# A change to a kernel

A Trainium2 kernel in raw Bass. Each change is traced through the code before it is run; then its result is given, and at the end why.

## The inputs

From the reference program:

~~~python
kernel_name = 'mk_flamingo_gated_d1_seqx_r4_5f5b74'
~~~

The reference program's inputs, by name, type and shape:

~~~text
x: float32 [4, 512, 512]
ctx_2048: float32 [4, 1024, 512]
g_xattn: float32 [1]
g_ffn: float32 [1]
L0_xattn_Wq: float32 [512, 512]
L0_xattn_bq: float32 [512]
L0_xattn_Wkv: float32 [512, 1024]
L0_xattn_bkv: float32 [1024]
L0_xattn_Wp: float32 [512, 512]
L0_xattn_bp: float32 [512]
L0_ffn_w1: float32 [2048, 512]
L0_ffn_b1: float32 [2048]
L0_ffn_ln_g: float32 [2048]
L0_ffn_ln_b: float32 [2048]
L0_ffn_w2: float32 [512, 2048]
L0_ffn_b2: float32 [512]
~~~

## The kernel

This version passes the check below. Parts that the changes do not touch are left out, as marked.

~~~python
from contextlib import ExitStack
import numpy as np
import concourse.bass as bass
from concourse import mybir
F32 = mybir.dt.float32
BF16 = mybir.dt.bfloat16
FP16 = mybir.dt.float16
U16 = mybir.dt.uint16
U8 = mybir.dt.uint8
ALU = mybir.AluOpType
ACT = mybir.ActivationFunctionType
AX_X = mybir.AxisListType.X
RADD = bass.bass_isa.ReduceOp.add
P = 128
C = 512
CT = C // P
H = 16
D = C // H
ROWS = 4 * 512
KEYS = 4 * 1024
QT = ROWS // P
KT = KEYS // P
INNER = 2048
IT = INNER // P
EPS = 1e-5
QK_SCALE = float(np.float32(1.0) / np.float32(np.sqrt(D)))
ROUND = 1.5 * 2.0 ** 23
UP16S = 1536.0
LOG255 = float(np.log(255.0))
UNITS = H * QT
WIDTHS = (1536, 1536, 1024)
STARTS = (0, 1536, 3072)
WIDEST = max(WIDTHS)
NCH = len(WIDTHS)
def ds(start, size):
    return bass.ds(start, size)
def after(eng, sem, value):
    if not isinstance(value, int) or value > 0:
        eng.wait_ge(sem, value)
def pipelined(eng, total, unroll, lag, step):
    for g in range(total + lag):
        step(g, g % unroll)
def live(g, total):
    return not isinstance(g, int) or 0 <= g < total
def unit_head(g):
    return g >> 4
def heads(ap):
    return ap.rearrange("p (h d) -> p h d", d=D)
def part(parts, a):
    return parts[:, a * CT:(a + 1) * CT, :].rearrange("p k c -> p (k c)")
def per_head(ap):
    return ap.unsqueeze(2).to_broadcast([P, H, D])
class Core:
    def __init__(self, nc, stack, stage):
        self.nc, self.stack, self.stage = nc, stack, stage
    def sb(self, name, shape, dt):
        return self.stack.enter_context(self.nc.sbuf_tensor(f"{self.stage}_{name}", shape, dt))
    def ps(self, name, shape, dt):
        return self.stack.enter_context(self.nc.psum_tensor(f"{self.stage}_{name}", shape, dt))
    def sem(self, name):
        return self.stack.enter_context(self.nc.semaphore(f"{self.stage}_{name}"))
# ... lines 62 to 78 left out
def project_queries(nc, t, kept, next_loads):
    with ExitStack() as stack:
# ... lines 81 to 83 left out
        X_BUFS = 4
# ... lines 85 to 132 left out
        QPER = 6
        W_LAG = 2
        def store_queries(eng, i, stored):
            eng.wait_ge(q_kept, (i + 1) * QT // 4)
            part = slice(i * ROWS // 4, (i + 1) * ROWS // 4)
            for g in range(H // 4):
                eng.dma_start(t["q_ints"][4 * g:4 * g + 4, :, part].rearrange("h d r -> (h d) r"),
                              q_stage[:, g, part]).then_inc(stored, 16)
        with nc.Block() as block:
            @block.sync
            def _(sp):
                def load_x(g, s):
                    after(sp, xn_ready, g - X_BUFS + 1)
                    sp.dma_start(x_in[s][:, :], x_tiles[:, ds(g, 1), :]).then_inc(x_loaded[s], 16)
                def load_pieces(g, s):
                    after(sp, w_summed, 2 * (g - 1))
                    for w in range(2):
                        sp.dma_start(w_in[w][s][:, :], w_pieces[w][:, ds(g, 1), :]).then_inc(w_loaded[s], 16)
# ... lines 151 to 220 left out
            def _(pool):
                pool.memset(kept["ident32"][:, :], 0.0).then_inc(ident_math, 1)
                pool.wait_ge(ident_math, 1)
                pool.affine_select(out=kept["ident32"][:, :], in_=kept["ident32"][:, :], compare_op=ALU.not_equal,
                                   fill=1.0, base=0, pattern=[[-1, P]], channel_multiplier=1).then_inc(ident_math, 1)
                pool.wait_ge(ident_math, 2)
                pool.tensor_copy(kept["identb"][:, :], kept["ident32"][:, :])
                pool.tensor_copy(kept["ident16"][:, :], kept["ident32"][:, :]).then_inc(const, 1)
                for i in range(3):
                    store_queries(pool, i, q_stored)
                pool.wait_ge(total_ready, 1)
                pool.partition_all_reduce(total_all[:, :], total[:, :], P, RADD).then_inc(total_all_ready, 1)
            @block.vector
            def _(dve):
                dve.wait_ge(const, 1)
                dve.memset(eps[:, :], EPS).then_inc(const, 1)
                sq_tiles = sq[:, :].rearrange("p (h i) -> p h i", i=QT)
                def step(g, s):
# ... lines 239 to 243 left out
                    if live(g - 4, QT):
                        after(dve, q_ready, g - 3)
                        after(dve, q_math, done)
                        dve.tensor_tensor(raw[r][:, :], ps_q[r][:, :], bq[:, :], ALU.add).then_inc(q_math, 1)
                    if live(g, QT):
                        dve.wait_ge(x_now_loaded, loads)
# ... lines 250 to 274 left out
                    if live(g - 4, QT):
# ... lines 276 to 282 left out
                        after(dve, q_turned, g - 5)
                        dve.tensor_scalar(q_int[r][:, :], scaled[r][:, :], ROUND, -ROUND, ALU.add, ALU.add).then_inc(qint_ready, 1)
                pipelined(dve, QT, X_BUFS, 7, step)
                dve.wait_ge(qint_ready, QT)
                dve.tensor_scalar(kept["nsq"][:, :], sq[:, :], -1.0, None, ALU.mult)
                dve.wait_ge(w_summed, 2 * QT)
                dve.tensor_reduce(total[:, :], sums[:, :, :], AX_X, ALU.add).then_inc(total_ready, 1)
                dve.wait_ge(total_all_ready, 1)
                dve.tensor_scalar(kept["w_step"][:, :], total_all[:, :], 1.0 / (INNER * C), EPS, ALU.mult, ALU.max).then_inc(w_math, 1)
                dve.wait_ge(w_math, 1)
                dve.reciprocal(kept["w_scale"][:, :], kept["w_step"][:, :])
HEAD_AREA = (KEYS + ROWS) // 2
def key_area(area):
    return area[:, 0:KEYS // 2].bitcast(BF16)
def head_views(area):
    return (key_area(area)[0:3 * D, :], area[:, KEYS // 2:HEAD_AREA].bitcast(BF16)[0:3 * D, :])
IN_BUFS = 4
BLOCK = 512
KEY_BLOCKS = KEYS // BLOCK
def values_area(kept):
    return kept["w1T"][:, :, :].rearrange("p k n -> p (k n)").bitcast(F32)
def value_ints_area(kept):
    return kept["w2T"][:, 0:IT // 2, :].rearrange("p k c -> p (k c)")
def ctx_chunk_area(kept, slot):
    first = IT // 2 + 2 * slot
    return kept["w2T"][:, first:first + 2, :].rearrange("p k c -> p (k c)").bitcast(F32)
def tile_and_piece(t, g):
    ctx_tiles = t["ctx_2048"].rearrange("b (i p) c -> p (b i) c", p=P)
    w1_pieces = t["L0_ffn_w1"].rearrange("(i p) c -> p i c", p=P)
    w2_pieces = t["L0_ffn_w2"].rearrange("(i p) (j c) -> p i j c", p=P, c=C)
    piece = w2_pieces[:, g // 8, g % 8 // 2, :] if g % 2 else w1_pieces[:, g // 2, :]
    return ctx_tiles[:, g, :], piece
HEAD_PITCH = 3 * D
KEY_ROW = (H - 1) * HEAD_PITCH + P
def key_part(tile, a):
    return tile[:, 0:H * HEAD_PITCH].rearrange("p (h a d) -> p h a d", a=3, d=D)[:, :, a, :]
def project_keys_values(nc, t, kept, wk, bk, wv, bp, gates, weights_in, gates_in, ctx_in, ctx_loaded, w_in, w_loaded, k_first, q_first):
    with ExitStack() as stack:
        c = Core(nc, stack, "kv")
        PART_BUFS = 4
# ... lines 323 to 334 left out
        TERN_BUFS = 4
        tern = [c.sb(f"tern{i}", [P, C], BF16) for i in range(TERN_BUFS)]
        XB_BUFS = 4
# ... lines 338 to 368 left out
        NPER = 5
        K_STORES = 2
        PER_BLOCK = BLOCK // P
        STEPS = KT + 5
        XB_LOAD, XB_ADD, XB_STORE = 2, 4, 6
        x_tiles = t["x"].rearrange("b (i p) c -> p (b i) c", p=P)
        xb_tiles = t["xb"].rearrange("b (i p) c -> p (b i) c", p=P)
        def row_tile(g, first):
            i = (g - first) // 2
            return i if (g - first) % 2 == 0 and 0 <= i < QT else None
        with nc.Block() as block:
# ... lines 380 to 460 left out
                def round_weights(m):
                    n = m % IN_BUFS
                    act.wait_ge(w_loaded[n], 16 * (m // IN_BUFS + 1))
                    act.activation(w_in[n][:, :], w_in[n][:, :], ACT.Identity,
                                   bias=up_down[:, 0:1], scale=kept["w_scale"][:, m % 2:m % 2 + 1]).then_inc(w_upped, 1)
                    act.wait_ge(w_upped, m + 1)
                    after(act, tern_stored[m % TERN_BUFS], 16 * (m // TERN_BUFS))
                    act.activation(tern[m % TERN_BUFS][:, :], w_in[n][:, :], ACT.Sign, bias=up_down[:, 1:2]).then_inc(tern_ready, 1)
                def keep_values(j):
                    act.wait_ge(v_ready, j + 1)
                    act.activation(values[:, j * BLOCK:(j + 1) * BLOCK], ps_v[:, :], ACT.Identity,
                                   bias=kept["bv"][:, 0:1], scale=1.0).then_inc(v_kept, 1)
# ... lines 473 to 505 left out
            def _(pool):
# ... lines 507 to 520 left out
                def step(g):
                    if g == 3:
                        pool.wait_ge(gates_ready, 1)
                        pool.tensor_scalar(bp[:, :], bp[:, :], kept["gate_tanh"][:, 0:1], 0.0, ALU.mult, ALU.add).then_inc(gated_ready, 1)
                    i = row_tile(g, XB_ADD)
                    if i is not None:
                        pool.wait_ge(gated_ready, 1)
                        pool.wait_ge(xb_loaded[i % XB_BUFS], 16 * (i // XB_BUFS + 1))
                        pool.tensor_tensor(xb[i % XB_BUFS][:, :], xb[i % XB_BUFS][:, :], bp[:, :], ALU.add).then_inc(xb_ready, 1)
                    n = g - 3
                    if live(n, KT):
# ... lines 532 to 541 left out
            def _(dve):
# ... lines 543 to 547 left out
                def largest_values(j):
                    dve.wait_ge(v_kept, j + 1)
                    dve.tensor_reduce(v_mag[:, j:j + 1], values[:, j * BLOCK:(j + 1) * BLOCK], AX_X, ALU.max,
                                      apply_absolute_value=True).then_inc(v_math, 1)
                def step(g):
                    if live(g - 1, KT):
# ... lines 554 to 557 left out
                        after(dve, kv_math, done)
                        dve.tensor_tensor(raw[r][:, :], ps_k[r][:, :], bk[:, :], ALU.add).then_inc(kv_math, 1)
                        dve.wait_ge(kv_math, done + 1)
                        dve.tensor_reduce(small[r][:, 0, :], heads(raw[r][:, :]), AX_X, ALU.max,
# ... lines 562 to 569 left out
                    if live(n, KT):
                        dve.wait_ge(rounded, n + 1)
                        after(dve, rest_low_ready, 2 * n - 3)
                        dve.scalar_tensor_tensor(heads(kq[n % 2][:, :]), heads(norm[n % 2][:, :]), -ROUND, per_head(small[n % 2][:, 1, :]),
                                                 ALU.add, ALU.mult).then_inc(kq_ready, 1)
                    j = (g - 9) // PER_BLOCK
                    if g % PER_BLOCK == 1 and live(j, KEY_BLOCKS):
# ... lines 577 to 589 left out
def flat(tensor):
    return tensor[:, :, :].rearrange("p a b -> p (a b)")
def by_tile(ap):
    return ap.rearrange("p (k q) -> p k q", q=P)
def attend_and_finish(nc, t, kept, o_sum, den, wp, bp, head_area, stored):
    with ExitStack() as stack:
        c = Core(nc, stack, "att")
        S_BUFS = 3
        R_BUFS = 2
        T_BUFS = 2
        C_BUFS = 4
        PIECES = 2
        HALF = KT // 2
# ... lines 603 to 613 left out
        RING = 4
# ... lines 615 to 641 left out
        K_AT, Q_AT = (1, 4, 7, 10), (2, 5, 8)
        KQ_LOADS = 16 * (len(K_AT) + len(Q_AT))
        K_PIECE = KEYS // len(K_AT)
        GROUP_UNITS, GROUPS = 4 * QT, CT
        BLOCK_UNITS, FIRST_CHUNK, LOAD_AHEAD = CT + 1, 4, 6
        QUARTER = KEYS // 4
        SCALE_AT, INTS_AT, TURN_AT = 46, 46, 9
        CHUNKS = KEY_BLOCKS * CT
        W1_AT, W2_HIGH_AT, W2_LOW_AT = 190, 222, 238
        C_LAG, V_FIRST = 2, 2
        V_LAG, O_LAG = 5, 4
        UNROLL = 2 * QT
        WP_AT, WP_SCALE = 196, (206, 208, 210, 212)
        EARLY_LOADS, EARLY_TILES = (242, 243), 4
        EARLY_PE = {(247, 0): (0, None), (248, 0): (0, 0), (248, 2): (0, 1), (249, 0): (0, 2), (249, 2): (0, 3),
                    (250, 2): (1, None), (252, 0): (1, 0), (252, 2): (1, 1), (253, 0): (1, 2), (253, 2): (1, 3)}
        def chunk_of(g):
            n = g % GROUP_UNITS - FIRST_CHUNK
            j, k = n // BLOCK_UNITS, n % BLOCK_UNITS
            group = g // GROUP_UNITS + 1
            return (group, j, k) if group < GROUPS and 0 <= j < KEY_BLOCKS and k < CT else None
        def chunk_index(group, j, k):
            return (group - 1) * CHUNKS + j * CT + k
        def block_index(group, j):
            return (group - 1) * KEY_BLOCKS + j
        PAIRS = QT // 2
        HALVES = 2
        FF_HALF = INNER // HALVES
        TURN_BUFS = 4
        ROW_BUFS = 4
        NINE = 9
        X_BUFS = 4
        power = c.sb("power", [P, 2], F32)
# ... lines 675 to 691 left out
        dev = c.sb("dev", [P, QT], F32)
        dev_mean = c.sb("dev_mean", [P, QT], F32)
        rstd_2 = c.sb("rstd_2", [P, QT], F32)
# ... lines 695 to 734 left out
        dev_ready = c.sem("dev_ready")
        dev_mean_ready = c.sem("dev_mean_ready")
        rstd_2_ready = c.sem("rstd_2_ready")
# ... lines 738 to 749 left out
        early, late = head_areas
# ... lines 751 to 769 left out
        def mixed_bank(i):
            return ps_v[:, :] if i < 2 else scores[0][:, FF_HALF:WIDEST]
        x_tiles = t["xb"].rearrange("b (i p) c -> p (b i) c", p=P)
        out_tiles = t["out"].rearrange("b (i p) c -> p (b i) c", p=P)
        def slot(i):
            return o_sum[:, i * C:(i + 1) * C]
        def pair_of(r):
            return (2 * r, 2 * r + 1) if 0 <= r < PAIRS else ()
        def both(tensor, r):
            return tensor[:, 2 * r:2 * r + 2]
        LAST, APART = PAIRS - 1, 2 * PAIRS - 5
        def out_bank(i):
            return ps_v if i >= APART and i % 2 else ps_o
        with nc.Block() as block:
            @block.sync
            def _(sp):
                def load_head(h, at):
                    slot = h % 2
                    if at == K_AT[0]:
                        after(sp, scores_ready, (h - 1) * QT * NCH)
                    if at in K_AT:
                        rows = slice(K_AT.index(at) * K_PIECE, (K_AT.index(at) + 1) * K_PIECE)
                        sp.dma_start_transpose(key_area(head_areas[slot])[:, rows].rearrange("p (a q) -> p a q", a=1),
                                               t["k_rows"][rows, h * HEAD_PITCH:h * HEAD_PITCH + P]).then_inc(kq_loaded[slot], 16)
                    if at in Q_AT:
                        part = Q_AT.index(at)
                        sp.dma_start(q_head[slot][part * D:(part + 1) * D, :], t["q_ints"][h, :, :]).then_inc(kq_loaded[slot], 16)
                def load_chunk(group, j, k):
                    n = chunk_index(group, j, k)
                    after(sp, chunk_done, n - RING + 1)
                    sp.dma_start(ctx_chunk[n % RING], t["ctx_T"][j, :, k, :]).then_inc(chunk_loaded[n % RING], 16)
                def turn_values(h):
                    sp.wait_ge(ints_ready, 4 * (h // 4 + 1))
                    after(sp, pv_ready, (h - 1) * QT)
                    sp.dma_start_transpose(v_head[h % 2][:, :].rearrange("p (k d) -> p k d", d=D),
                                           value_ints[h % 4 * D:(h % 4 + 1) * D, :]).then_inc(v_turned[h % 2], 16)
                def turn_weights(n, sem_of):
                    j, i = n // 2 % 4, n // 8
                    out = kept["w2T"][:, j * CT:(j + 1) * CT, i * P:(i + 1) * P] if n % 2 else kept["w1T"][:, :, n // 2 * P:(n // 2 + 1) * P]
                    sp.dma_start_transpose(out, t["terns"][n, :, :]).then_inc(sem_of, 16)
                def load_x(i):
                    if i < QT:
                        after(sp, x_ready, i - X_BUFS + 1)
                        sp.dma_start(x_in[i % X_BUFS], x_tiles[:, i, :]).then_inc(x_loaded[i % X_BUFS], 16)
# ... lines 814 to 818 left out
                for g in range(UNITS):
# ... lines 820 to 831 left out
                    if g >= W2_HIGH_AT and (g - W2_HIGH_AT) % 2 == 0 and (g - W2_HIGH_AT) // 2 < len(w2_high):
                        sp.wait_ge(chunk_done, (GROUPS - 1) * CHUNKS)
                        turn_weights(w2_high[(g - W2_HIGH_AT) // 2], w_turned)
                    if g >= W2_LOW_AT and (g - W2_LOW_AT) % 2 == 0 and (g - W2_LOW_AT) // 2 < len(w2_low):
                        sp.wait_ge(v_turned[(H - 1) % 2], 16 * H // 2)
                        turn_weights(w2_low[(g - W2_LOW_AT) // 2], w_turned)
# ... lines 838 to 871 left out
            def _(pe):
                def keep_clock(unit, slot, at, times):
                    spare = scores[unit % 2][:, WIDTHS[2]:WIDEST]
                    for _ in range(times):
                        pe.matmul(spare, q_head[slot][:, at:at + P], k_head[slot][:, 0:C], start=True, stop=True)
                def value_chunk(group, j, k):
                    n = chunk_index(group, j, k)
                    pe.wait_ge(chunk_loaded[n % RING], 16 * (n // RING + 1))
                    if k == 0:
                        after(pe, block_kept, block_index(group, j))
                    pe.matmul(ps_v[:, :], wp[:, k, group * P:(group + 1) * P], ctx_chunk[n % RING],
                              start=(k == 0), stop=(k == CT - 1)).then_inc(chunk_done, 1)
                def weigh(r):
                    h = r // QT
                    if r % QT == 0:
                        pe.wait_ge(v_turned[h % 2], 16 * (h // 2 + 1))
                    pe.wait_ge(probs_ready, r * PIECES + PIECES)
                    after(pe, o_kept, r)
                    for k in range(KT):
                        last = pe.matmul(ps_o[:, 0:D], probsT[r % C_BUFS][:, k, :],
                                         v_head[h % 2][:, k * D:(k + 1) * D], start=(k == 0), stop=(k == KT - 1))
                    last.then_inc(pv_ready, 1)
                def turn_out(i):
                    pe.wait_ge(out_scaled, i + 1)
                    after(pe, out_kept, i)
                    after(pe, x_ready, min(i, 2))
                    for k in range(CT):
                        last = pe.transpose(ps_in[:, k, :], out_now[i % 2][:, k * P:(k + 1) * P], kept["ident32"][:, :])
                    last.then_inc(out_turned, 1)
                def project(i, first=0, stop=CT):
                    if first == 0:
                        if i == 0:
                            pe.wait_ge(wp_ready, CT)
                        pe.wait_ge(out_kept, i + 1)
                        after(pe, x_ready, i)
                    for k in range(first, stop):
                        last = pe.matmul(mixed_bank(i), outT[:, k, :], wp[:, k, :], start=(k == 0), stop=(k == CT - 1))
                    if stop == CT:
                        last.then_inc(proj_ready, 1)
                def early_work(i, k):
                    if k is None:
                        turn_out(i)
                    else:
                        project(i, k, k + 1)
                def step(g, s):
                    slot, at = s // QT, (s % QT) * P
                    if live(g, UNITS) and s % QT == 0:
                        after(pe, kq_loaded[slot], ((g >> 5) + slot) * KQ_LOADS)
                    for j in range(NCH):
                        if live(g, UNITS):
# ... lines 922 to 926 left out
                            last.then_inc(scores_ready, 1)
                        if j == 0 and live(g, UNITS) and chunk_of(g):
                            value_chunk(*chunk_of(g))
                        elif j == 0 and live(g, UNITS):
                            if (g, j) in EARLY_PE:
                                early_work(*EARLY_PE[g, j])
                            elif live(g - V_LAG, UNITS):
                                keep_clock(g - 1, slot, at, 3)
                        if j == 1 and live(g - V_LAG, UNITS):
                            weigh(g - V_LAG)
                        if j == 2 and live(g - V_LAG, UNITS):
                            if (g, j) in EARLY_PE:
                                early_work(*EARLY_PE[g, j])
                            else:
                                keep_clock(g, slot, at, 3)
                for g in range(UNITS):
                    step(g, g % UNROLL)
                def turn_ints(i):
                    pe.wait_ge(upped_1_ready, i + 1)
                    pe.wait_ge(parts_ready, i // 2 + 1)
                    after(pe, ints_kept, i)
                    for k in range(CT):
                        pe.transpose(ps_n[:, k, :], upped_1[i % 2][:, k * P:(k + 1) * P], kept["ident16"][:, :])
                    pe.transpose(ps_n[0:NINE, CT, :].bitcast(BF16), inv_parts[i // 2 % 2][:, i % 2, :],
                                 kept["identb"][:, :]).then_inc(ints_turned, 1)
# ... lines 952 to 964 left out
                def sum_weights():
                    pe.wait_ge(o_kept, UNITS)
                    for k in range(IT):
                        last = pe.matmul(ps_o[0:P // 2, :], ones[:, 0:P // 2], kept["w2T"][:, k, :], start=(k == 0), stop=(k == IT - 1))
                    last.then_inc(sums_ready, 1)
                def second_product(i):
                    pe.wait_ge(sum_math, 3)
                    pe.wait_ge(ints_2_turned[i % TURN_BUFS], 16 * (i // TURN_BUFS + 1))
                    bank = out_bank(i)
                    if i == APART:
                        pe.wait_ge(out_kept, QT)
                    else:
                        after(pe, result_ready, i if i < APART else i - 1)
                    pe.matmul(bank[:, :], less[:, :], sum_parts, start=True, stop=False)
                    for k in range(IT):
                        last = pe.matmul(bank[:, :], turned[i % TURN_BUFS][:, k, :], kept["w2T"][:, k, :], start=False, stop=(k == IT - 1))
                    last.then_inc(out_ready, 1)
# ... lines 982 to 985 left out
                for r in range(1, PAIRS + 3):
                    mixed, fed, done = pair_of(r), pair_of(r - 1), pair_of(r - 3)
                    if mixed and done:
                        first_product(fed[0])
                        project(mixed[0])
                        turn_out(mixed[1])
                        second_product(done[0])
                        project(mixed[1])
                        first_product(fed[1])
                        second_product(done[1])
                    else:
                        for i in range(2):
                            if mixed and (i or r == 1):
                                turn_out(mixed[i])
                            if r == 1:
                                weigh(UNITS - 4 + 2 * i)
                            if fed:
                                first_product(fed[i])
                            if mixed:
                                project(mixed[i])
# ... lines 1006 to 1017 left out
            def _(act):
                def keep_values(group, j):
                    act.wait_ge(chunk_done, chunk_index(group, j, CT - 1) + 1)
                    if j == 0:
                        act.wait_ge(ints_ready, 4 * group)
                    act.activation(values[:, j * BLOCK:(j + 1) * BLOCK], ps_v[:, :], ACT.Identity,
                                   bias=kept["bv"][:, group:group + 1], scale=1.0).then_inc(block_kept, 1)
                def quantise_values(group, i):
                    cols = slice(i * QUARTER, (i + 1) * QUARTER)
                    if i == 0:
                        after(act, scale_math, 3 * group)
                        if group:
                            for slot in range(2):
                                act.wait_ge(v_turned[slot], 16 * 2 * group)
                    act.activation(values[:, cols], values[:, cols], ACT.Identity,
                                   bias=round_up[:, 0:1], scale=kept["v_inv"][:, group:group + 1]).then_inc(v_upped, 1)
                    act.wait_ge(v_upped, 4 * group + i + 1)
                    act.activation(value_ints[:, cols], values[:, cols], ACT.Copy, bias=-ROUND).then_inc(ints_ready, 1)
                def keep_heads(r):
                    act.wait_ge(pv_ready, r + 1)
                    act.copy(o_sum[:, (r % QT) * C + (r // QT) * D:(r % QT) * C + (r // QT + 1) * D],
                             ps_o[:, 0:D]).then_inc(o_kept, 1)
                def exponentials(g):
                    u = g % S_BUFS
                    act.wait_ge(row_ready, g + 1)
                    if live(g - R_BUFS, UNITS):
                        act.wait_ge(pairs_turned[g % T_BUFS], (g // T_BUFS) * 16)
                    act.activation(pairs[g % R_BUFS][:, :].bitcast(U8).rearrange("p (c two) -> p two c", two=2),
                                   scaled[u][:, :].rearrange("p (two c) -> p two c", two=2), ACT.Exp,
                                   bias=bias_row[:, u:u + 1], scale=-1.0, accum_out=den[:, g:g + 1]).then_inc(pairs_ready, 1)
                def scale_weights(k):
                    if k == 0:
                        act.wait_ge(wp_loaded, 16)
                        act.wait_ge(scale_math, 3 * (GROUPS - 1))
                    act.activation(wp[:, k, :], wp[:, k, :], ACT.Copy, scale=kept["sv"][:, k:k + 1]).then_inc(wp_ready, 1)
                def keep_out(i):
                    act.wait_ge(out_turned, i + 1)
                    after(act, proj_ready, i)
                    act.copy(outT, ps_in).then_inc(out_kept, 1)
                def silu(i):
                    if i == 0:
                        act.wait_ge(pairs_ready, UNITS)
                    after(act, upped_2_ready, i - ROW_BUFS + 1)
                    for half in range(HALVES):
                        act.wait_ge(h_ready, HALVES * i + half + 1)
                        act.activation(rows[i % ROW_BUFS][:, half * FF_HALF:(half + 1) * FF_HALF], ps_h[half], ACT.Silu,
                                       scale=step_1[:, i:i + 1]).then_inc(silu_ready, 1)
                def gelu(i):
                    act.wait_ge(silu_ready, HALVES * (i + 1))
                    act.activation(rows[i % ROW_BUFS], rows[i % ROW_BUFS], ACT.Gelu,
                                   accum_out=h_sum[:, i:i + 1]).then_inc(gelu_ready, 1)
                def deviate(i):
                    act.wait_ge(mean_ready, i + 1)
                    after(act, dev_ready if i % 2 else y_sq_ready, i)
                    act.activation(squares, rows[i % ROW_BUFS], ACT.Square, bias=mean_neg[:, i:i + 1],
                                   accum_out=dev[:, i:i + 1]).then_inc(dev_ready, 1)
                def square(i):
                    act.wait_ge(y_ready, i + 1)
                    if i % 2:
                        act.wait_ge(y_sq_ready, i)
                    elif i == 2 * LAST:
                        act.wait_ge(dev_ready, QT)
                    act.activation(squares, rows[i % ROW_BUFS], ACT.Square, accum_out=y_sq[:, i:i + 1]).then_inc(y_sq_ready, 1)
                def centre(i):
                    act.wait_ge(mean_less_ready, i + 1)
                    after(act, upped_1_ready, i - 1)
                    act.activation(centred[i % 2], slot(i), ACT.Identity, bias=mean_less[:, i:i + 1], scale=1.0).then_inc(centred_ready, 1)
                def keep_ints(i):
                    act.wait_ge(ints_turned, i + 1)
                    after(act, h_ready, HALVES * (i - 1))
                    act.activation(ints_1[i % 2][:, :, :], ps_n[:, 0:CT, :], ACT.Copy, bias=-UP16S)
                    act.copy(inv_T[i % 2][:, :], ps_n[0:NINE, CT, :].bitcast(BF16)).then_inc(ints_kept, 1)
                act.wait_ge(const, 1)
                for g in range(UNITS):
                    if g < V_FIRST:
                        quantise_values(0, 2 * g)
                        quantise_values(0, 2 * g + 1)
                    if chunk_of(g) and chunk_of(g)[2] == CT - 1:
                        keep_values(*chunk_of(g)[0:2])
                    i = (g % GROUP_UNITS - INTS_AT) // 2
                    if g % 2 == 0 and 0 <= i < 4 and g // GROUP_UNITS + 1 < GROUPS:
                        quantise_values(g // GROUP_UNITS + 1, i)
                    if live(g - O_LAG, UNITS):
# ... lines 1101 to 1111 left out
                    if g == UNITS - 1:
                        keep_ints(0)
                    exponentials(g)
                keep_ints(1)
                for r in range(1, PAIRS + 3):
                    mixed, fed, normed = pair_of(r), pair_of(r - 1), pair_of(r - 2)
                    if r == 1:
                        keep_heads(UNITS - 4)
                    if mixed:
                        keep_out(mixed[0])
                    if fed:
                        silu(fed[0])
                    if r == 1:
                        keep_heads(UNITS - 3)
                    for i in normed:
                        square(i)
                    late = bool(mixed and pair_of(r - 3))
                    if mixed:
                        keep_out(mixed[1])
                        centre(mixed[0])
                    if fed and not late:
                        silu(fed[1])
                    if r == 1:
                        keep_heads(UNITS - 2)
                    if late:
                        gelu(fed[0])
                        deviate(fed[0])
                        centre(mixed[1])
                        silu(fed[1])
                        gelu(fed[1])
                        deviate(fed[1])
                    elif r - 1 == LAST:
                        for i in fed:
                            gelu(i)
                            deviate(i)
                    else:
                        for i in fed:
                            gelu(i)
                        if r == 1:
                            keep_heads(UNITS - 1)
                        if fed:
                            deviate(fed[0])
                        if mixed:
                            centre(mixed[1])
                        if fed:
                            deviate(fed[1])
                    for i in mixed:
                        keep_ints(i)
            @block.gpsimd
            def _(pool):
                def lowest(g):
                    u = g % S_BUFS
                    pool.wait_ge(scaled_ready, (g + 1) * NCH)
                    after(pool, row_ready, g)
                    pool.tensor_scalar(low_row[:, :], low[u][:, 0:1], low[u][:, 1:2], low[u][:, 2:3],
                                       ALU.min, ALU.min).then_inc(low_ready, 1)
                    pool.wait_ge(low_ready, g + 1)
                    pool.tensor_scalar(bias_row[:, u:u + 1], low_row[:, :], 1.0, LOG255, ALU.mult, ALU.add).then_inc(row_ready, 1)
                def unpack_half(g, parity):
                    b = g % T_BUFS
                    pool.wait_ge(pairs_turned[b], (g // T_BUFS + 1) * 16)
                    after(pool, pv_ready, g - C_BUFS + 1)
                    bytes_now = pairsT[b][:, :, :].rearrange("p k q -> p (k q)").bitcast(U8)
                    pool.tensor_copy(probsT[g % C_BUFS][:, parity * HALF:(parity + 1) * HALF, :].rearrange("p k q -> p (k q)"),
                                     bytes_now.rearrange("p (n two) -> p two n", two=2)[:, parity, :]).then_inc(probs_ready, 1)
                def unpack(g):
                    for parity in range(PIECES):
                        unpack_half(g, parity)
                def scale_out(i):
                    pool.wait_ge(p_step_ready, 2 if i < EARLY_TILES else 4)
                    pool.wait_ge(o_kept, min(UNITS - QT + i + 1, UNITS))
                    if i == 0:
                        pool.wait_ge(scores_ready, (UNITS - QT) * NCH)
                    after(pool, out_turned, i - 1)
                    pool.tensor_tensor(heads(out_now[i % 2]), heads(slot(i)), steps[:, :, i:i + 1].to_broadcast([P, H, D]),
                                       ALU.mult).then_inc(out_scaled, 1)
                def negate_mean(i):
                    pool.wait_ge(mv_ready, i + 1)
                    pool.tensor_scalar(mean_less[:, i:i + 1], mv[:, i, 0:1], -1.0, 0.0, ALU.mult, ALU.add).then_inc(mean_less_ready, 1)
                def invert_sd(r):
                    pool.tensor_scalar(both(var, r), mv[:, 2 * r:2 * r + 2, 1], 1.0 + EPS, EPS * EPS, ALU.mult, ALU.add).then_inc(var_ready, 1)
                    pool.wait_ge(var_ready, r + 1)
                    pool.tensor_tensor(both(rstd_1, r), both(var, r), power[:, :], ALU.pow).then_inc(rstd_1_ready, 1)
                def split_inverse(r):
                    parts = inv_parts[r % 2]
                    def third(a):
                        return parts[:, :, 3 * a:3 * a + 3]
                    whole = both(step_1_inv, r).unsqueeze(2)
                    rest = [inv_rest[:, a, :].unsqueeze(2) for a in range(2)]
                    done = 4 * r
                    pool.wait_ge(row_1_math, PER_1 * (r + 1))
                    after(pool, ints_turned, 2 * (r - 1))
                    pool.tensor_copy(third(0), whole.to_broadcast([P, 2, 3])).then_inc(inv_math, 1)
                    pool.wait_ge(inv_math, done + 1)
                    pool.tensor_tensor(rest[0], whole, parts[:, :, 0:1], ALU.subtract).then_inc(inv_math, 1)
                    pool.wait_ge(inv_math, done + 2)
                    pool.tensor_copy(third(1), rest[0].to_broadcast([P, 2, 3])).then_inc(inv_math, 1)
                    pool.wait_ge(inv_math, done + 3)
                    pool.tensor_tensor(rest[1], rest[0], parts[:, :, 3:4], ALU.subtract).then_inc(inv_math, 1)
                    pool.wait_ge(inv_math, done + 4)
                    pool.tensor_copy(third(2), rest[1].to_broadcast([P, 2, 3])).then_inc(parts_ready, 1)
                def add_bias_2(i):
                    pool.wait_ge(centred_ready, i + 1)
                    pool.tensor_tensor(slot(i), slot(i), b2, ALU.add).then_inc(xb2_ready, 1)
                def mean(i):
                    pool.wait_ge(gelu_ready, i + 1)
                    pool.tensor_tensor(mean_neg[:, i:i + 1], h_sum[:, i:i + 1], inv_n[:, :], ALU.mult).then_inc(mean_ready, 1)
                def invert_dev(r):
                    pool.wait_ge(dev_ready, 2 * r + 2)
                    pool.tensor_scalar(both(dev_mean, r), both(dev, r), 1.0 / INNER, EPS, ALU.mult, ALU.add).then_inc(dev_mean_ready, 1)
                    pool.wait_ge(dev_mean_ready, r + 1)
                    pool.tensor_tensor(both(rstd_2, r), both(dev_mean, r), power[:, :], ALU.pow).then_inc(rstd_2_ready, 1)
                def invert_dev_alone(i):
                    pool.wait_ge(dev_ready, i + 1)
                    pool.tensor_scalar(dev_mean[:, i:i + 1], dev[:, i:i + 1], 1.0 / INNER, EPS, ALU.mult, ALU.add).then_inc(dev_mean_ready, 1)
                    pool.wait_ge(dev_mean_ready, i - LAST + 1)
                    pool.tensor_tensor(rstd_2[:, i:i + 1], dev_mean[:, i:i + 1], power[:, 0:1], ALU.pow).then_inc(rstd_2_ready, 1)
                def invert_rms(r):
                    pool.wait_ge(y_sq_ready, 2 * r + 2)
                    pool.tensor_scalar(both(y_mean, r), both(y_sq, r), 1.0 / INNER, EPS, ALU.mult, ALU.add).then_inc(y_mean_ready, 1)
                    pool.wait_ge(y_mean_ready, r + 1)
                    pool.tensor_tensor(both(rms, r), both(y_mean, r), power[:, :], ALU.pow).then_inc(rms_ready, 1)
                def invert_rms_alone(i):
                    pool.wait_ge(y_sq_ready, i + 1)
                    pool.tensor_scalar(y_mean[:, i:i + 1], y_sq[:, i:i + 1], 1.0 / INNER, EPS, ALU.mult, ALU.add).then_inc(y_mean_ready, 1)
                    pool.wait_ge(y_mean_ready, i - LAST + 1)
                    pool.tensor_tensor(rms[:, i:i + 1], y_mean[:, i:i + 1], power[:, 0:1], ALU.pow).then_inc(rms_ready, 1)
                steps = den[:, :].rearrange("p (h i) -> p h i", i=QT)
                pool.memset(power[:, :], -0.5)
                pool.memset(ones[:, :], 1.0)
                pool.memset(less[:, :], -UP16S).then_inc(fin_const, 1)
                pool.memset(inv_n[:, :], -1.0 / INNER).then_inc(fin_const, 1)
                for g in range(UNITS - 1):
                    lowest(g)
# ... lines 1246 to 1264 left out
                for r in range(1, PAIRS + 2):
                    mixed, fed, normed = pair_of(r), pair_of(r - 1), pair_of(r - 2)
                    if mixed:
                        negate_mean(mixed[0])
                        if r + 1 < PAIRS:
                            scale_out(2 * r + 2)
                    if r >= 3 and fed:
                        pool.wait_ge(y_ready, 2 * r - 2)
                        for i in fed:
                            add_bias_2(i)
                    if r - 2 == LAST:
                        for i in normed:
                            invert_rms_alone(i)
                    elif normed:
                        invert_rms(r - 2)
                    late = bool(mixed and pair_of(r - 3))
                    for i in fed[:1] if late else fed:
                        mean(i)
                        if r - 1 == LAST:
                            invert_dev_alone(i)
                    if mixed:
                        negate_mean(mixed[1])
                        invert_sd(r)
                        if r + 1 < PAIRS:
                            scale_out(2 * r + 3)
                        split_inverse(r)
                    if late:
                        mean(fed[1])
                    if fed and r - 1 != LAST:
                        invert_dev(r - 1)
                    if r == 1:
                        pool.wait_ge(pv_ready, UNITS)
                        pool.memset(sum_parts, 0.0).then_inc(fin_const, 1)
                    if r == 2:
                        pool.wait_ge(b2_loaded, 16)
                        pool.tensor_scalar(b2, b2, gate_tanh[:, 1:2], 0.0, ALU.mult, ALU.add).then_inc(gated_ready, 1)
                        pool.wait_ge(gated_ready, 1)
                        for i in range(4):
                            add_bias_2(i)
            @block.vector
            def _(dve):
                dve.memset(round_up[:, :], ROUND).then_inc(const, 1)
                def add_mixed(i):
                    dve.wait_ge(x_loaded[i % X_BUFS], 16 * (i // X_BUFS + 1))
                    dve.wait_ge(proj_ready, i + 1)
                    dve.scalar_tensor_tensor(slot(i), mixed_bank(i), gate_tanh[:, 0:1], x_in[i % X_BUFS],
                                             ALU.mult, ALU.add).then_inc(x_ready, 1)
                    dve.wait_ge(x_ready, i + 1)
                    dve.bn_stats(stats[:, i % 2, :], slot(i)).then_inc(stats_ready, 1)
                    dve.wait_ge(stats_ready, i + 1)
                    dve.bn_aggr(mv[:, i, :], stats[:, i % 2, :]).then_inc(mv_ready, 1)
                def largest(i):
                    dve.wait_ge(centred_ready, i + 1)
                    dve.tensor_reduce(row_1[:, 0, i:i + 1], centred[i % 2], AX_X, ALU.max,
                                      apply_absolute_value=True).then_inc(max_ready, 1)
                def step_first(r):
# ... lines 1321 to 1323 left out
                    dve.wait_ge(max_ready, 2 * r + 2)
                    dve.tensor_tensor(part[1], part[0], both(rstd_1, r), ALU.mult).then_inc(row_1_math, 1)
                    dve.wait_ge(row_1_math, done + 1)
                    dve.tensor_scalar(part[2], part[1], 1e-5, None, ALU.max).then_inc(row_1_math, 1)
                    dve.wait_ge(row_1_math, done + 2)
                    dve.tensor_scalar(both(step_1, r), part[2], w_part[:, 0:1], None, ALU.mult).then_inc(row_1_math, 1)
                    dve.reciprocal(part[3], part[2]).then_inc(row_1_math, 1)
                    dve.wait_ge(row_1_math, done + 4)
                    dve.reciprocal(both(step_1_inv, r), both(step_1, r)).then_inc(row_1_math, 1)
                    dve.scalar_tensor_tensor(part[4], part[3], 127.0, both(rstd_1, r), ALU.mult, ALU.mult).then_inc(row_1_math, 1)
                    dve.wait_ge(row_1_math, done + 6)
                def quantise_first(i):
                    after(dve, ints_turned, i - 1)
                    dve.tensor_scalar(upped_1[i % 2], centred[i % 2], row_1[:, 4, i:i + 1], UP16S,
                                      ALU.mult, ALU.add).then_inc(upped_1_ready, 1)
                def centre_row(i):
                    row = rows[i % ROW_BUFS]
                    dve.wait_ge(dev_ready, i + 1)
                    dve.scalar_tensor_tensor(row, row, mean_neg[:, i:i + 1], ln_g, ALU.add, ALU.mult).then_inc(u_ready, 1)
                def scale_row(i):
                    row = rows[i % ROW_BUFS]
                    dve.wait_ge(rstd_2_ready, i // 2 + 1 if i < 2 * LAST else i - LAST + 1)
                    dve.wait_ge(u_ready, i + 1)
                    dve.scalar_tensor_tensor(row, row, rstd_2[:, i:i + 1], ln_b, ALU.mult, ALU.add).then_inc(y_ready, 1)
                def normalise(i):
                    centre_row(i)
                    scale_row(i)
                def largest_2(i):
                    dve.wait_ge(y_ready, i + 1)
                    dve.tensor_reduce(y_max[:, i:i + 1], rows[i % ROW_BUFS], AX_X, ALU.max,
                                      apply_absolute_value=True).then_inc(y_max_ready, 1)
                def step_rows(first, stop, order, rms_done):
                    done = PER_2 * order
                    part = [row_2[:, n, first:stop] for n in range(4)]
                    dve.wait_ge(rms_ready, rms_done)
                    dve.wait_ge(y_max_ready, stop)
                    dve.tensor_tensor(part[0], y_max[:, first:stop], rms[:, first:stop], ALU.mult).then_inc(row_2_math, 1)
                    dve.wait_ge(row_2_math, done + 1)
                    dve.tensor_scalar(part[1], part[0], 1e-5, None, ALU.max).then_inc(row_2_math, 1)
                    dve.wait_ge(row_2_math, done + 2)
# ... lines 1364 to 1368 left out
                def step_second(r):
                    step_rows(2 * r, 2 * r + 2, r, r + 1)
                def step_second_alone(i):
                    step_rows(i, i + 1, i - LAST, i - LAST + 1)
                def quantise_second(i):
                    if i >= 2:
                        dve.wait_ge(ints_2_turned[(i - 2) % TURN_BUFS], 16 * ((i - 2) // TURN_BUFS + 1))
                    dve.tensor_scalar(upped_2[i % 2], rows[i % ROW_BUFS], row_2[:, 3, i:i + 1], UP16S,
                                      ALU.mult, ALU.add).then_inc(upped_2_ready, 1)
                def result(i):
                    dve.wait_ge(xb2_ready, i + 1)
                    dve.wait_ge(out_ready, i + 1)
                    dve.scalar_tensor_tensor(slot(i), out_bank(i)[:, :], step_2[:, i:i + 1], slot(i), ALU.mult, ALU.add).then_inc(result_ready, 1)
                def scale_group(group):
                    dve.wait_ge(block_kept, block_index(group + 1, 0))
                    dve.tensor_reduce(v_largest[:, :], values[:, :], AX_X, ALU.max,
                                      apply_absolute_value=True).then_inc(scale_math, 1)
                    dve.wait_ge(scale_math, 3 * (group - 1) + 1)
                    dve.tensor_scalar(kept["sv"][:, group:group + 1], v_largest[:, :], 1.0 / 127.0, 1e-8, ALU.mult, ALU.max).then_inc(scale_math, 1)
                    dve.wait_ge(scale_math, 3 * (group - 1) + 2)
                    dve.reciprocal(kept["v_inv"][:, group:group + 1], kept["sv"][:, group:group + 1]).then_inc(scale_math, 1)
                def invert_steps(first, stop):
                    steps = den[:, :].rearrange("p (h i) -> p h i", i=QT)[:, :, first:stop]
                    done = 0 if first == 0 else 2
                    dve.wait_ge(pairs_ready, UNITS - QT + stop)
                    dve.reciprocal(steps, steps).then_inc(p_step_ready, 1)
                    dve.wait_ge(p_step_ready, done + 1)
                    dve.tensor_scalar(steps, steps, 1e-8, None, ALU.max).then_inc(p_step_ready, 1)
                for g in range(UNITS):
# ... lines 1398 to 1403 left out
                    if g == 254:
                        add_mixed(1)
                    if g % GROUP_UNITS == SCALE_AT and g // GROUP_UNITS + 1 < GROUPS:
                        scale_group(g // GROUP_UNITS + 1)
                    u = g % S_BUFS
# ... lines 1409 to 1418 left out
                invert_steps(EARLY_TILES, QT)
                for r in range(1, LAST + 2):
                    mixed, normed, done = pair_of(r), pair_of(r - 2), pair_of(r - 3)
                    for i in normed:
# ... lines 1423 to 1445 left out
                    if r == 2:
# ... lines 1447 to 1451 left out
                        dve.tensor_tensor(sum_parts[D:D + 1, :], ps_o[D:D + 1, :], sum_hi[D:D + 1, :], ALU.subtract).then_inc(sum_math, 1)
                older, (one, other) = pair_of(LAST - 1), pair_of(LAST)
                normalise(one)
                largest_2(one)
# ... lines 1456 to 1466 left out
def gated_layer(nc, x, ctx_2048, g_xattn, g_ffn, L0_xattn_Wq, L0_xattn_bq, L0_xattn_Wkv, L0_xattn_bkv, L0_xattn_Wp, L0_xattn_bp,
                L0_ffn_w1, L0_ffn_b1, L0_ffn_ln_g, L0_ffn_ln_b, L0_ffn_w2, L0_ffn_b2, out):
    t = {
# ... lines 1470 to 1474 left out
        "k_rows": nc.dram_tensor("k_rows", (KEYS, KEY_ROW), BF16, kind="Internal").ap(),
        "q_ints": nc.dram_tensor("q_ints", (H, D, ROWS), BF16, kind="Internal").ap(),
        "b1_rows": nc.dram_tensor("b1_rows", (9, INNER), BF16, kind="Internal").ap(),
        "ctx_T": nc.dram_tensor("ctx_T", (KEY_BLOCKS, P, CT, BLOCK), F32, kind="Internal").ap(),
        "xb": nc.dram_tensor("xb", (4, 512, C), F32, kind="Internal").ap(),
        "terns": nc.dram_tensor("terns", (KT, P, C), BF16, kind="Internal").ap(),
# ... lines 1481 to 1519 left out
_INS = ["x", "ctx_2048", "g_xattn", "g_ffn", "L0_xattn_Wq", "L0_xattn_bq", "L0_xattn_Wkv", "L0_xattn_bkv", "L0_xattn_Wp", "L0_xattn_bp",
        "L0_ffn_w1", "L0_ffn_b1", "L0_ffn_ln_g", "L0_ffn_ln_b", "L0_ffn_w2", "L0_ffn_b2"]
_OUTS = [((4, 512, C), "float32")]
def kernel(**inputs):
# ... lines 1524 to 1529 left out
    for name in _INS:
        a = _np.ascontiguousarray(inputs[name])
        arrays[f"in_{name}_dram"] = a
        args.append(nc.dram_tensor(f"in_{name}_dram", a.shape, _mybir.dt.from_np(a.dtype), kind="ExternalInput").ap())
    for i, (shape, dtype) in enumerate(_OUTS):
        dt = _mybir.dt.from_np(_np.dtype(dtype))
        args.append(nc.dram_tensor(f"out_{i}_dram", shape, dt, kind="ExternalOutput").ap())
# ... lines 1537 to 1540 left out
~~~

## The check

Each version is built for the chip and then run in the instruction-level simulator with its race detector on. The run must end, and the outputs must be finite and agree with the reference within bounds. A version can fail by a data race, a semaphore race, a deadlock, NaN or inf, wrong values, a read of memory that it has not written, or a refusal by the build. The simulator fills memory that was never written with NaN and refuses most reads of bytes that still belong to an earlier tile.

## Change 1, to the kernel above

~~~diff
--- before.py
+++ after.py
@@ -1075,8 +1075,8 @@
                     act.wait_ge(y_ready, i + 1)
                     if i % 2:
                         act.wait_ge(y_sq_ready, i)
-                    elif i == 2 * LAST:
-                        act.wait_ge(dev_ready, QT)
+                    else:
+                        act.wait_ge(dev_ready, i + 2)
                     act.activation(squares, rows[i % ROW_BUFS], ACT.Square, accum_out=y_sq[:, i:i + 1]).then_inc(y_sq_ready, 1)
                 def centre(i):
                     act.wait_ge(mean_less_ready, i + 1)
@@ -1139,8 +1139,11 @@
                         centre(mixed[1])
                         silu(fed[1])
                         gelu(fed[1])
+                        keep_ints(mixed[0])
+                        keep_ints(mixed[1])
                         deviate(fed[1])
-                    elif r - 1 == LAST:
+                        continue
+                    if r - 1 == LAST:
                         for i in fed:
                             gelu(i)
                             deviate(i)
@@ -1216,15 +1219,10 @@
                 def mean(i):
                     pool.wait_ge(gelu_ready, i + 1)
                     pool.tensor_tensor(mean_neg[:, i:i + 1], h_sum[:, i:i + 1], inv_n[:, :], ALU.mult).then_inc(mean_ready, 1)
-                def invert_dev(r):
-                    pool.wait_ge(dev_ready, 2 * r + 2)
-                    pool.tensor_scalar(both(dev_mean, r), both(dev, r), 1.0 / INNER, EPS, ALU.mult, ALU.add).then_inc(dev_mean_ready, 1)
-                    pool.wait_ge(dev_mean_ready, r + 1)
-                    pool.tensor_tensor(both(rstd_2, r), both(dev_mean, r), power[:, :], ALU.pow).then_inc(rstd_2_ready, 1)
-                def invert_dev_alone(i):
+                def invert_dev(i):
                     pool.wait_ge(dev_ready, i + 1)
                     pool.tensor_scalar(dev_mean[:, i:i + 1], dev[:, i:i + 1], 1.0 / INNER, EPS, ALU.mult, ALU.add).then_inc(dev_mean_ready, 1)
-                    pool.wait_ge(dev_mean_ready, i - LAST + 1)
+                    pool.wait_ge(dev_mean_ready, i + 1)
                     pool.tensor_tensor(rstd_2[:, i:i + 1], dev_mean[:, i:i + 1], power[:, 0:1], ALU.pow).then_inc(rstd_2_ready, 1)
                 def invert_rms(r):
                     pool.wait_ge(y_sq_ready, 2 * r + 2)
@@ -1280,8 +1278,8 @@
                     late = bool(mixed and pair_of(r - 3))
                     for i in fed[:1] if late else fed:
                         mean(i)
-                        if r - 1 == LAST:
-                            invert_dev_alone(i)
+                        if late or r - 1 == LAST:
+                            invert_dev(i)
                     if mixed:
                         negate_mean(mixed[1])
                         invert_sd(r)
@@ -1290,8 +1288,10 @@
                         split_inverse(r)
                     if late:
                         mean(fed[1])
-                    if fed and r - 1 != LAST:
-                        invert_dev(r - 1)
+                        invert_dev(fed[1])
+                    elif r - 1 != LAST:
+                        for i in fed:
+                            invert_dev(i)
                     if r == 1:
                         pool.wait_ge(pv_ready, UNITS)
                         pool.memset(sum_parts, 0.0).then_inc(fin_const, 1)
@@ -1342,7 +1342,7 @@
                     dve.scalar_tensor_tensor(row, row, mean_neg[:, i:i + 1], ln_g, ALU.add, ALU.mult).then_inc(u_ready, 1)
                 def scale_row(i):
                     row = rows[i % ROW_BUFS]
-                    dve.wait_ge(rstd_2_ready, i // 2 + 1 if i < 2 * LAST else i - LAST + 1)
+                    dve.wait_ge(rstd_2_ready, i + 1)
                     dve.wait_ge(u_ready, i + 1)
                     dve.scalar_tensor_tensor(row, row, rstd_2[:, i:i + 1], ln_b, ALU.mult, ALU.add).then_inc(y_ready, 1)
                 def normalise(i):
~~~

### Trace

1. Hunks in order.
   - ACT `square(i)`: every even i now waits `dev_ready >= i + 2`. It guards `squares`, and only i = 14 waited before.
   - ACT loop: in a late turn both `keep_ints` move ahead of `deviate(fed[1])`, then `continue`. The `elif` becomes `if`. Touches `ints_1`, `inv_T`, `ps_n`, `squares`, `dev`, `ints_kept`, `dev_ready`.
   - Pool `invert_dev` is now per tile instead of per pair: `dev_mean`, `rstd_2`, `dev_mean_ready`, `rstd_2_ready`.
   - Pool loop, first half: `invert_dev(fed[0])` runs right after its mean in late turns and for pair 7.
   - Pool loop, second half: `invert_dev(fed[1])` follows `mean(fed[1])` in late turns. The `elif` handles both tiles in early turns.
   - DVE `scale_row`: waits `rstd_2_ready >= i + 1`.

2. Ranges. QT = 16, so PAIRS = 8 and LAST = 7. `mixed` is non-empty for r = 1..7 and `fed` for r = 1..8. `late` needs `pair_of(r - 3)` and `mixed`, so r = 3..7. ACT runs r = 1..10, Pool runs r = 1..9.

3. Is each tile inverted once, in index order?
   - r = 1: `late` is false and r - 1 = 0, so the `elif` does tiles 0, 1. r = 2 gives 2, 3.
   - r = 3: `mean(4)`, `invert_dev(4)`, later `mean(5)`, `invert_dev(5)`. r = 7 gives 12, 13.
   - r = 8: `late` is false and `r - 1 == LAST` gives 14, 15 in the first loop. The `elif` is false, so nothing repeats.
   - r = 9: `fed` is empty.
   
   That makes sixteen increments of each semaphore. At tile i the Pool wait `dev_mean_ready >= i + 1` needs the increment just issued: 1 at i = 0, 9 at i = 8, 16 at i = 15. The old pair count ended at 7 + 2 = 9, which fitted the old formula `i - LAST + 1` = 9 at i = 15. The printed consumer `scale_row` asks for 1..16, so the numbering changes together.

4. Operands. `dev[:, i:i + 1]`, `dev_mean[:, i:i + 1]` and `power[:, 0:1]` are [P, 1] F32 in SBUF. Pool touches no PSUM. `power` is filled by the printed memset before the loops, and the removed single-tile helper had the same shapes. `dev` column i is written by `deviate(i)`, and `pool.wait_ge(dev_ready, i + 1)` orders the read. The pow is separated from its input by the `dev_mean_ready` wait, so the Trainium skill's GPSIMD page, on consecutive Pool instructions not being a barrier, is respected.

5. Can `scale_row(i)` now run before `deviate(i + 1)` completes, and does that hurt? Yes, it can.
   - Rows: tile i and tile i + 1 use different `rows[i % ROW_BUFS]` with four buffers, so the row accesses are apart. `centre_row(i)` waits `dev_ready >= i + 1` before overwriting row i.
   - `squares`: `square(i)` overwrites what `deviate(i + 1)` wrote. Formerly the pair inversion made `y_ready` imply both deviations. Now `act.wait_ge(dev_ready, i + 2)` says it directly.

6. The chain on `squares`, written out.
   - r = 1: `deviate(0)`, then `deviate(1)` after `dev_ready >= 1`.
   - r = 2: `square(0)` after `dev_ready >= 2`, `square(1)` after `y_sq_ready >= 1`, `deviate(2)` after `y_sq_ready >= 2`, `deviate(3)` after `dev_ready >= 3`.
   - r = 5: `square(6)` after 8 deviations, `square(7)`, `deviate(8)` after `y_sq_ready >= 8`, `deviate(9)` after `dev_ready >= 9`.
   - r = 8: `square(12)` after 14, `square(13)`, `deviate(14)` after `y_sq_ready >= 14`, `deviate(15)`.
   - r = 9: `square(14)` after 16, `square(15)`.
   
   Every neighbouring pair of writes has a wait. Each `dev_ready` threshold counts deviations issued in an earlier ACT turn, so none points forward.

7. Does `continue` drop work? In late turns it skips the early branches and the final `for i in mixed: keep_ints(i)`, but both are already called. The `r == 1` heads are not in a late turn. r = 8 takes the `r - 1 == LAST` branch; r = 1, 2, 9, 10 take `else`, as before.

8. Are the moved `keep_ints` safe for their buffers? At r = 3, `keep_ints(6)` waits `ints_turned >= 7` and `h_ready >= 10`, covering products 0..4, so the old reader of slot 0 is done. `keep_ints(7)` waits `h_ready >= 12`, covering tile 5. PE issues `first_product(fed[1])` for tile 5 earlier in that turn, and ACT has already consumed it in `silu(5)`. `turn_ints(7)` waits `ints_kept >= 7`, so `ps_n` is not rewritten under the read. `first_product` is partly left out; its own waits are not guessed at. The move adds no writer to its inputs.

9. Can `keep_ints(6)` or `(7)` wait on something behind `deviate(5)`? `turn_ints` needs `upped_1_ready` and `parts_ready >= 4`. Pool issues `split_inverse(3)` before `mean(5)` and `invert_dev(5)`. `split_inverse(3)` needs DVE's `step_first(3)`, fed by `centre(7)`, which ACT issues before the moved calls, and by `invert_sd(3)`. The DVE pairs printed for turn 3 are mixed 3, normed 1 and done 0; pair 2 is not among them. PE's `second_product(0)` and `(1)` depend on old results and turned integers. No printed edge leads to `deviate(5)`. The DVE body and the end of the PE turn are left out.

10. Does the earlier `invert_dev(4)` block Pool in a cycle? Pool stops until `deviate(4)`, holding back `negate_mean(7)`, `invert_sd(3)`, `scale_out(9)` and `split_inverse(3)`.
    - ACT reaches `deviate(4)` through `square(2)`, `square(3)`, `keep_out(7)`, `centre(6)`, `gelu(4)`.
    - `centre(6)` needs `negate_mean(6)`, already issued. `keep_out(7)` needs `scale_out(7)`, from Pool turn 2. The squares need `rstd_2` for 2, 3, also from turn 2. `mean(4)` precedes the inversion.
    - `centre(7)`, the first user of `negate_mean(7)`, follows `deviate(4)` on ACT.
    
    At r = 7, `deviate(12)` has the same prerequisites: `negate_mean(14)` issued, `scale_out(15)` from turn 6. The cycle does not form.

11. `invert_dev(5)` waits for `deviate(5)`, which waits for `mean(5)`, issued just before on Pool. ACT reaches it after `keep_ints(7)`, whose Pool input `split_inverse(3)` precedes `mean(5)`. The order closes. In the next turn `invert_rms(2)` needs squares of 4, 5, which need `rstd_2_ready` 5 and 6, both already issued.

12. Forecast: the riskiest new access is `square(i)` writing `squares` after an earlier-released `scale_row(i)`; `act.wait_ge(dev_ready, i + 2)` closes it. The next risk is the moved `keep_ints`, closed by `split_inverse` preceding `mean(fed[1])`. Arithmetic per column is unchanged, counts match and no cycle appears. What is left is the unprinted DVE and PE lines. The version should pass.

Verdict before the run: it passes the check (chance of passing: 90 in 100).

### Result

The version passed the check. It also gave the right result on a Trainium2 chip.

## Why change 1 passed

A near version failed with a data race:

~~~text
RaceCondition: Single-core race (core 0)
WRITE(att_head_area) without proper synchronization with prior op WRITE(att_head_area) which is Activation instruction #915, but this WRITE is only synchronized with Activation instructions through #912.
Prior Instruction I-19965 : ACT Activation wait:S[att_dev_ready]>=5 out=[dt.bfloat16@att_head_area_set+4096:[[6144, 128], [1, 2048]], dt.float32@att_dev_set+5:[[16, 128], [1, 1]]] in=[dt.float32@att_scaled0_set+2048:[[4096, 128], [1, 2048]], dt.float32@att_mean_neg_set+5:[[16, 128], [1, 1]], 1, 0] func=ActivationFunctionType.Square  update:S[att_dev_ready]++1
[cut]
~~~

From that version to this one:

~~~diff
--- before.py
+++ after.py
@@ -1076,6 +1076,6 @@
                     if i % 2:
                         act.wait_ge(y_sq_ready, i)
-                    elif i == 2 * LAST:
-                        act.wait_ge(dev_ready, QT)
+                    else:
+                        act.wait_ge(dev_ready, i + 2)
                     act.activation(squares, rows[i % ROW_BUFS], ACT.Square, accum_out=y_sq[:, i:i + 1]).then_inc(y_sq_ready, 1)
                 def centre(i):
~~~

Per-tile inversion weakens what `y_ready` proves. `scale_row(4)` now needs only `rstd_2_ready` 5, and `invert_dev(4)` needs only `dev_ready` 5, so `deviate(5)` may still be writing `squares` when `square(4)` is free to write it. In the passing kernel, for tiles 0 to 13, `pool.wait_ge(dev_ready, 2 * r + 2)` in the pair inversion made `y_ready` cover both deviations. Tile 14 had its own wait on `dev_ready` for `QT`. The new `act.wait_ge(dev_ready, i + 2)` restores this for every even tile: `square(4)` waits for 6, which includes `deviate(5)`.

The near version has that wait only under `elif i == 2 * LAST`. Its message names prior I-19965, with `wait:S[att_dev_ready]>=5`, `func=ActivationFunctionType.Square` and an output at `att_dev_set+5`: this is `deviate(5)`. The later write of `att_head_area` is not named; it is likely `square(4)`. It was synchronized only with Activation instructions through #912, while the prior one is #915.

The rule comes from the message and the repair together, since the printed message does not name the engine of the later write: issue order on the same Activation queue did not count as synchronization for two writes. The Trainium skill's PSUM page calls the ScalarE queue strict FIFO, so whether this pair would corrupt anything on a chip is open (not run).

The trace in hindsight. The forecast was right. Step 5 decided it, naming the early release and its wait; step 6 followed the `squares` chain. One sentence in step 6 is false: "Each `dev_ready` threshold counts deviations issued in an earlier ACT turn". `deviate(3)` waits for `dev_ready` 3, which includes `deviate(2)` of the same turn, though it is issued earlier, so no deadlock follows. Step 5's "Formerly the pair inversion made `y_ready` imply both deviations" holds for tiles 0 to 13 only; tiles 14 and 15 were inverted singly, and `square(14)` waited on `dev_ready` 16. Steps 8 and 9 rested partly on left-out lines of `first_product`, the DVE body and the PE turn; the pass settles their deadlock and race doubts for this check.

To carry over. When a paired step is split per tile, check which scratch buffer relied on the pair's larger semaphore count, and confirm that each later writer of that buffer still waits for the second tile's write.
